# A change to a kernel

A Trainium2 kernel in raw Bass. Each change is traced through the code before it is run; then its result is given, and at the end why.

## The inputs

The reference program's inputs, by name, type and shape:

~~~text
L0_attn_x: float32 [8, 512, 128]
L0_attn_wq_w: float32 [128, 128]
L0_attn_wq_b: float32 [128]
L0_attn_wk_w: float32 [128, 128]
L0_attn_wk_b: float32 [128]
L0_attn_wv_w: float32 [128, 128]
L0_attn_wv_b: float32 [128]
L0_ffn_w1_w: float32 [512, 128]
L0_ffn_w1_s: float32 [512]
L0_ffn_w2_w: float32 [512, 128]
L0_ffn_w2_s: float32 [512]
L0_ffn_h1_w: float32 [512, 512]
L0_ffn_h1_s: float32 [512]
L0_ffn_h2_w: float32 [512, 512]
L0_ffn_h2_s: float32 [512]
L0_ffn_w3_w: float32 [128, 512]
L0_ffn_w3_s: float32 [128]
L1_attn_Wq: float32 [128, 128]
L1_attn_Wk: float32 [128, 128]
L1_attn_Wv: float32 [128, 128]
L1_attn_Wo: float32 [128, 128]
L1_ffn_w_gate: float32 [352, 128]
L1_ffn_w_up: float32 [352, 128]
L1_ffn_w_down: float32 [128, 352]
L2_attn_norm_w: float32 [128]
L2_attn_Wq: float32 [128, 128]
L2_attn_bq: float32 [128]
L2_attn_Wk: float32 [128, 128]
L2_attn_bk: float32 [128]
L2_attn_Wv: float32 [128, 128]
L2_attn_bv: float32 [128]
L2_attn_Wo: float32 [128, 128]
L2_attn_bo: float32 [128]
L2_ffn_wqkv: float32 [2, 128, 1536]
L2_ffn_q_scale: float32 [2, 64]
L2_ffn_k_scale: float32 [2, 64]
L2_ffn_wo: float32 [2, 512, 128]
L2_ffn_ln_g: float32 [2, 128]
L2_ffn_ln_b: float32 [2, 128]
L2_ffn_w1: float32 [2, 128, 682]
L2_ffn_b1: float32 [2, 682]
L2_ffn_w2: float32 [2, 341, 128]
L2_ffn_b2: float32 [2, 128]
L3_attn_Wk: float32 [32, 128]
L3_attn_Wv: float32 [32, 128]
L3_attn_Wq: float32 [32, 128]
L3_attn_Wo: float32 [128, 32]
L3_attn_ckw: float32 [32, 4]
L3_attn_ckb: float32 [32]
L3_attn_cvw: float32 [32, 4]
L3_attn_cvb: float32 [32]
L3_attn_cqw: float32 [32, 4]
L3_attn_cqb: float32 [32]
L3_attn_mW1: float32 [32, 32]
L3_attn_mW2: float32 [32, 32]
L3_attn_aW: float32 [32, 128]
L3_attn_ab: float32 [32]
L3_attn_eW: float32 [32, 128]
L3_attn_eb: float32 [32]
L3_attn_tW: float32 [32, 128]
L3_attn_tb: float32 [32]
L3_attn_norm_g: float32 [128]
L3_attn_gW: float32 [128, 128]
L3_attn_gb: float32 [128]
L3_ffn_w12: float32 [8, 512, 128]
L3_ffn_w3: float32 [8, 128, 256]
L3_ffn_gate_w: float32 [8, 128]
~~~

## The kernel

This version passes the check below. Parts that the changes do not touch are left out, as marked.

~~~python
from contextlib import ExitStack
import numpy as np
import concourse.bass as bass
from concourse import mybir
F32 = mybir.dt.float32
BF16 = mybir.dt.bfloat16
U32 = mybir.dt.uint32
U16 = mybir.dt.uint16
ALU = mybir.AluOpType
ACT = mybir.ActivationFunctionType
AX = mybir.AxisListType
P = 128
BATCH, T, D = 8, 512, 128
NT = T // P
H, HD = 16, 8
NG = H // 4
# ... lines 17 to 22 left out
E3, H3 = 8, 256
BELOW = 1.0 - 2.0 ** -22
NOW = 3
# ... lines 26 to 37 left out
    def do(self, ins):
        self.tick(ins)
        self.wait()
# ... lines 41 to 56 left out
def sbuf(nc, ctx, name, shape, dt=F32):
    NAMED[name] = NAMED.get(name, 0) + 1
    if NAMED[name] > 1:
        name = f"{name}_{NAMED[name]}"
    return ctx.enter_context(nc.sbuf_tensor(name, shape, dt))
def keep_busy(nc, K, bank, n):
    for _ in range(n):
        nc.tensor.matmul(K.ps[:, bank, :], K.identb[:, :], K.filler[:, :], start=True, stop=True)
# ... lines 65 to 71 left out
    ch.do(nc.vector.tensor_reduce(s, blocks(V), AX.X, ALU.max, apply_absolute_value=True))
# ... lines 73 to 92 left out
    for _ in fp4_blocks(nc, ch, values, q[:, :, :].rearrange("p c d -> p (c d)"), *scr, P, 9 * D):
# ... lines 94 to 110 left out
def prepare(nc, K, layer, beside=None, then=None, save=None):
# ... lines 112 to 114 left out
    beside = beside or Beside().start(nc)
# ... lines 116 to 118 left out
        then = then(shifted)
    bq = K.b2_q[:, 0:1] if rms else None
    bk = K.b2_k[:, 0:1] if rms else None
    with ExitStack() as tmp:
# ... lines 123 to 125 left out
        with nc.Block() as block:
            @block.sync
            def _(sp):
                if save:
                    sp.dma_start(*save).then_inc(K.factor_stored, 16)
                for m in range(2):
                    sp.wait_ge(parts_ready, m + 1)
                    sp.dma_start(K.parts_d[m].rearrange("i p t -> p i t"),
                                 parts[:, m, :, :]).then_inc(K.saved, 16)
                if save:
                    sp.wait_ge(K.factor_stored, 16)
# ... lines 137 to 190 left out
            def _(pool):
                n = 2 * NT if rms else NT
                pool.wait_ge(var_ready, n // NT)
                nc.gpsimd.tensor_tensor(K.rstd[:, 0:n], K.var[:, 0:n], K.neghalf[:, 0:n],
                                        ALU.pow).then_inc(rstd_ready, 1)
                if then:
                    then[3](pool)
# ... lines 198 to 232 left out
            def _(act):
                if rms:
                    act.wait_ge(xr_turned, NT)
                    nc.scalar.activation(K.xrT[:, :], K.ps[:, 7, :], ACT.Identity,
                                         scale=K.rmsw_col[:, 0:1]).then_inc(xrT_ready, 1)
                    shift[0](act)
                else:
                    act.wait_ge(turned, NT)
                    nc.scalar.activation(srcT[:, :], K.ps[:, 6, :], ACT.Identity).then_inc(xnT_ready, 1)
                for m, b in enumerate((bq, bk)):
                    act.wait_ge(projected, m + 1)
                    nc.scalar.activation(parts[:, m, 0, :], K.ps[:, 4 + m, :], ACT.Identity,
                                         bias=0.0 if b is None else b).then_inc(first, 1)
                if not rms:
                    beside.run(beside.on_scalar, -22)
                for m in range(2):
                    act.wait_ge(left, m + 1)
                    nc.scalar.activation(parts[:, m, 1, :], rest[:, m, :], ACT.Identity).then_inc(first, 1)
                if not rms:
                    beside.run(beside.on_scalar, -20)
                if then:
                    then[1](act)
def spread_loads(nc, K, engine, queries=True, keys=True):
    engine.wait_ge(K.saved, 32)
    for g in range(NG):
        heads = slice(4 * g, 4 * g + 4)
        part = lambda m: K.parts_d[m].rearrange("i (d h) t -> i d h t", d=HD)[:, :, heads, :]
        if keys:
            engine.dma_start(K.ks[72:74, heads, :], K.ones_d[:, heads, :]).then_inc(K.spread[g], 16)
        for i in range(3):
            rows = slice(24 * i, 24 * i + 24)
            if queries:
                engine.dma_start(K.qs[rows, heads, :],
                                 part(0)[i].unsqueeze(0).to_broadcast([3, HD, 4, T])).then_inc(K.spread[g], 16)
            if keys:
                engine.dma_start(K.ks[rows, heads, :], part(1)).then_inc(K.spread[g], 16)
class Beside:
    BEFORE = 0
# ... lines 271 to 277 stand in the diff
    scalar = vector = gpsimd = tensor
    def run(self, work, step=1 << 20):
        while self.due.setdefault(id(work), -(1 << 10)) <= step:
            self.due[id(work)] = next(work, 1 << 30)
    def start(self, nc):
        self.due, self.started = {}, True
        self.on_tensor, self.on_scalar = self.tensor(nc.tensor), self.scalar(nc.scalar)
        self.on_vector, self.on_gpsimd = self.vector(nc.vector), self.gpsimd(nc.gpsimd)
        return self
def attention(nc, K, causal, wo=None, bo=None, combine=True, beside=None, after_store=False,
# ... lines 288 to 290 left out
    QUADS, LAG, KR = 3, 12, 74
# ... lines 292 to 299 left out
    beside = beside or Beside()
    beside.first_read, beside.first_uses = reduced, PER * NG
    if not beside.started:
        beside.start(nc)
    scale = float(1.0 / np.sqrt(HD))
# ... lines 305 to 315 left out
        _, maxima, second, _, _ = at_step(s)
# ... lines 317 to 320 left out
    with ExitStack() as tmp:
# ... lines 322 to 326 left out
        with nc.Block() as block:
            @block.tensor
            def _(pe):
# ... lines 330 to 333 left out
                def first_scores(n):
# ... lines 335 to 344 left out
                    if causal:
                        n_heads = len(heads)
                        diagonal = K.ps[:, b, 0:n_heads * keys].rearrange("p (j k) -> p j k", k=keys)[:, :, keys - P:keys]
                        mm = nc.tensor.matmul(diagonal, K.identb[:, :],
# ... lines 349 to 351 left out
                def second_scores(m):
                    g, (k, j) = m // 16, divmod(m % 16, 4)
                    h, b = 4 * g + j, bank("second", m)
                    if m % 16 == 0:
# ... lines 356 to 363 stand in the diff
                    for g in maxima:
# ... lines 365 to 379 left out
                    for n, m in zip((first + [None, None])[0:2], (second + [None, None])[0:2]):
                        if n is not None:
                            first_scores(n)
                            if causal and beside.FILLERS_FROM <= s < LAG:
                                keep_busy(nc, K, 3, 2 if waits_first and n == first[0] and s else 1)
                        if m is not None:
                            second_scores(m)
                            if causal and s > 8 * NG + 1 and beside.KEEPS_BUSY:
                                keep_busy(nc, K, 0, 1)
# ... lines 389 to 399 stand in the diff
                        if g and k == 0:
                            pe.wait_ge(att_ready, g)
                        q0 = k * P if causal else 0
                        for j in range(4):
                            mm = nc.tensor.matmul(K.ps[32 * j:32 * j + 32, 5, q0:T], K.v32[:, k, 4 * g + j, :],
                                                  probs[:, 4 * (q % QUADS) + j, q0:T], start=(k == 0),
                                                  stop=(k == NT - 1), tile_position=(0, 32 * j))
                        mm.then_inc(weighed, 1)
                        if beside.LAST_FILLERS and q == 4 * NG - 1:
                            keep_busy(nc, K, bank("second", 4 * q + 1), beside.LAST_FILLERS[1])
                    if s in beside.FILLED:
                        keep_busy(nc, K, *beside.FILLED[s])
# ... lines 412 to 417 stand in the diff
                    mm.then_inc(att_turned, 1)
# ... lines 419 to 423 left out
                keep_busy(nc, K, 3, 8 if causal else 12)
            @block.scalar
            def _(act):
                for s in range(-beside.BEFORE, STEPS):
# ... lines 428 to 434 left out
                    for m in second:
# ... lines 436 to 439 left out
                        act.wait_ge(scored2, m + 1)
                        q0 = k * P if causal else 0
# ... lines 442 to 452 left out
                if wo is not None:
                    act.wait_ge(att_turned, 1)
                    act.wait_ge(oturned, NG)
                    nc.scalar.activation(oT[:, 0, :], K.ps[:, 0, :], ACT.Identity).then_inc(attT_ready, 1)
            @block.sync
            def _(sp):
                if after_store:
                    sp.wait_ge(K.late_landed, 16 * K.late_loads)
                if load:
                    sp.dma_start(*load).then_inc(K.pool[60], 16)
                if not fetched:
                    spread_loads(nc, K, sp)
                for g in range(NG):
                    sp.wait_ge(hi_ready, g + 1)
                    sp.wait_ge(lo_ready, g + 1)
                    for i in range(2):
                        sp.dma_start(K.qs[72 + i:73 + i, 4 * g:4 * g + 4, :], mparts[:, g % 2, i, :]).then_inc(rows, 16)
                    sp.wait_ge(rows, 32 * (g + 1))
                if load:
                    sp.wait_ge(K.pool[60], 16)
            @block.gpsimd
            def _(pool):
                if causal:
# ... lines 476 to 481 stand in the diff
                                                channel_multiplier=-1).then_inc(masked, 1)
                beside.run(beside.on_gpsimd)
# ... lines 484 to 534 left out
        K.clear(spread=True)
class TernaryFfn(Beside):
# ... lines 537 to 540 left out
        self.nc, self.K = nc, K
        self.hid, self.gelu_done, self.out_done, self.g_in, self.g_ready, self.tanh_done = K.pool[24:30]
        self.h = K.region
        self.g = sbuf(nc, ctx, "hid_b", [P, 4, T])
        self.gate, self.half = K.g[:, :, :], self.g[:, 0, :].rearrange("p (t d) -> p t d", t=NT)
    def tensor(self, pe):
        nc, K = self.nc, self.K
# ... lines 548 to 567 left out
    def scalar(self, act):
        nc, K = self.nc, self.K
        for layer, (s, dst) in enumerate(((K.s0_h1, self.g), (K.s0_h2, self.h))):
            for c in range(4):
# ... lines 572 to 574 left out
                nc.scalar.activation(dst[:, c, :], K.ps[:, 6 + n % 2, :], ACT.Gelu,
                                     scale=s[:, c:c + 1]).then_inc(self.gelu_done, 1)
# ... lines 577 to 580 left out
        nc, K = self.nc, self.K
# ... lines 582 to 590 left out
class Fp4Ffn(Beside):
# ... lines 592 to 598 left out
        self.nc, self.K = nc, K
        (self.vec, self.xq_ready, self.turned, self.xqT_ready, self.projected, self.silu_done, self.h_done,
         self.hq_ready, self.hturned, self.hT_ready, self.down, self.g_ready) = K.pool[24:36]
        self.tanh_done = K.pool[36]
# ... lines 603 to 608 left out
        self.half, self.gate = [self.hT[:, i, :].rearrange("p (t d) -> p t d", t=NT) for i in range(2)]
    def tensor(self, pe):
        nc, K = self.nc, self.K
# ... lines 612 to 625 left out
                             start=True, stop=True).then_inc(self.projected, 1)
        for c in range(3):
# ... lines 628 to 634 stand in the diff
            for t in range(NT):
                mm = nc.tensor.transpose(K.ps[0:n, 6 + c % 2, t * P:(t + 1) * P], self.h[:, t, c * P:c * P + n],
                                         K.ident[:, :])
            mm.then_inc(self.hturned, 1)
        for t in range(NT):
            yield self.DOWN_STEP + t
            if t == 0:
                pe.wait_ge(self.hT_ready, 3)
# ... lines 643 to 647 left out
    def scalar(self, act):
        nc, K = self.nc, self.K
# ... lines 650 to 663 left out
        nc.scalar.activation(self.half, K.ps[:, 7, :].rearrange("p (t d) -> p t d", t=NT), ACT.Tanh,
                             scale=0.5).then_inc(self.tanh_done, 1)
    def vector(self, dve):
        nc, K = self.nc, self.K
        ch = Chain(dve, self.vec)
        step = -self.BEFORE
        yield step
        for _ in fp4_blocks(nc, ch, K.xn[:, :, :].rearrange("p t d -> p (t d)"),
                            self.xq[:, :, :].rearrange("p t d -> p (t d)"), *self.scr, P, NT * D):
# ... lines 673 to 684 left out
        for _ in fp4_blocks(nc, ch, flat, flat, *self.scr, P, NT * I1):
# ... lines 686 to 692 left out
class LateExperts(Beside):
    def __init__(self, nc, K, early):
        self.nc, self.K = nc, K
# ... lines 696 to 700 left out
    UP = -22, -21, -10, -10, -4.5, -2.5
    DOWN = -9, -2, 1
    HID = -9.6, -9.6, -7.5, -5.5, -2.5, -1.5
    ADD = -2.9, -1.2, 1
    GATE, GATE_READ, SCORES, DONE = -20, -8.5, -1, 8
    def tensor(self, pe):
        nc, K = self.nc, self.K
# ... lines 708 to 744 left out
        nc, K = self.nc, self.K
# ... lines 746 to 752 left out
        nc, K = self.nc, self.K
        ch = Chain(dve, self.vec)
# ... lines 755 to 787 left out
        nc, K = self.nc, self.K
# ... lines 789 to 792 left out
class AllLateExperts(LateExperts):
    UP, HID = range(2 * (E3 - NOW)), range(2 * (E3 - NOW))
    DOWN = ADD = range(E3 - NOW)
# ... lines 796 to 800 left out
        nc, K = self.nc, self.K
# ... lines 802 to 805 left out
        nc, K = self.nc, self.K
# ... lines 807 to 809 left out
class MiddleExpert(Beside):
    EXPERT = NOW
    UP, READ = ((1.5, 2.5), (7.5, 9.5)), (5, 11)
    PRODUCTS, DOWN, OUT = (5, 11), (14.5, 16.5, 18.5, 20.5), 23
    def __init__(self, nc, K, slots):
        self.nc, self.K = nc, K
        self.h, self.gate, self.value = slots[0:2], slots[2], slots[3]
        (self.up, self.read, self.silu_done, self.hid_ready, self.out_done, self.scaled, self.used) = K.pool[17:24]
    def tensor(self, pe):
        nc, K = self.nc, self.K
# ... lines 820 to 837 left out
    def scalar(self, act):
        nc, K = self.nc, self.K
        for c in range(2):
# ... lines 841 to 846 left out
            nc.scalar.activation(self.h[c], K.ps[:, 6, :], ACT.Tanh, scale=0.5).then_inc(self.read, 1)
            nc.scalar.activation(self.gate, K.ps[:, 6, :], ACT.Identity, scale=0.5).then_inc(self.read, 1)
            nc.scalar.activation(self.value, K.ps[:, 7, :], ACT.Identity).then_inc(self.read, 1)
        yield self.OUT
        act.wait_ge(self.out_done, 1)
        for t in range(NT):
            nc.scalar.activation(self.gate[:, t * D:(t + 1) * D], K.ps[:, 6, t * P:(t + 1) * P], ACT.Identity,
                                 scale=K.pb[:, t, self.EXPERT:self.EXPERT + 1]).then_inc(self.scaled, 1)
    def gpsimd(self, pool):
        nc, K = self.nc, self.K
        for c in range(2):
            yield self.PRODUCTS[c]
            pool.wait_ge(self.read, 3 * c + 3)
            nc.gpsimd.tensor_tensor(self.h[c], self.h[c], self.gate, ALU.mult).then_inc(self.silu_done, 1)
            pool.wait_ge(self.silu_done, 3 * c + 1)
            nc.gpsimd.tensor_tensor(self.h[c], self.h[c], self.gate, ALU.add).then_inc(self.silu_done, 1)
            pool.wait_ge(self.silu_done, 3 * c + 2)
            nc.gpsimd.tensor_tensor(self.h[c], self.h[c], self.value, ALU.mult).then_inc(self.hid_ready, 1)
            if c == 0:
                pool.wait_ge(self.hid_ready, 1)
                pool.engine_nop().then_inc(self.silu_done, 1)
        yield self.OUT + 1
        pool.wait_ge(self.scaled, NT)
        pool.wait_ge(self.first_added, len(range(NOW + TAIL, E3)))
        y = K.y_experts[:, :, :].rearrange("p t d -> p (t d)")
# ... lines 872 to 879 stand in the diff
        (self.up, self.out_done, self.y_halved, self.vec, self.tanh_done, self.hid_ready, self.used,
         self.multiplied, self.added, self.f_ready) = K.pool[62:72]
    def tensor(self, pe):
        nc, K = self.nc, self.K
        for c in range(2):
# ... lines 885 to 910 stand in the diff
        nc.scalar.activation(self.slots[0], y, ACT.Tanh, scale=0.5).then_inc(self.y_halved, 1)
        nc.scalar.activation(self.slots[1], y, ACT.Identity, scale=0.5).then_inc(self.y_halved, 1)
    def vector(self, dve):
        nc, K = self.nc, self.K
        ch = Chain(dve, self.vec)
# ... lines 916 to 930 stand in the diff
        ch.wait()
        add.then_inc(self.used, 1)
    def gpsimd(self, pool):
        nc, K = self.nc, self.K
        yield self.DONE
        g = K.g[:, :, :].rearrange("p t d -> p (t d)")
        pool.wait_ge(self.y_halved, 2)
        nc.gpsimd.tensor_tensor(self.slots[0], self.slots[0], self.slots[1], ALU.mult).then_inc(self.multiplied, 1)
        pool.wait_ge(self.multiplied, 1)
        nc.gpsimd.tensor_tensor(self.slots[0], self.slots[0], self.slots[1], ALU.add).then_inc(self.added, 1)
        pool.wait_ge(self.added, 1)
        pool.wait_ge(self.factor_normed, 1)
        nc.gpsimd.tensor_tensor(g, g, self.slots[0], ALU.mult).then_inc(self.f_ready, 1)
def merged(*works):
    due = [next(w, None) for w in works]
    while any(d is not None for d in due):
# ... lines 947 to 949 left out
class Fp4ThenExperts(Fp4Ffn):
# ... lines 951 to 953 left out
    def __init__(self, nc, K, ctx, early):
        super().__init__(nc, K, ctx, early)
        self.experts = LateExperts(nc, K, early)
        parts = K.parts[:, :, :, :].rearrange("p m i t -> p (m i t)").bitcast(F32)
# ... lines 958 to 965 stand in the diff
        yield from merged(super().scalar(act), self.experts.scalar(act), self.middle.scalar(act),
                          self.tail.scalar(act))
    def vector(self, dve):
        yield from merged(super().vector(dve), self.experts.vector(dve), self.tail.vector(dve))
    def gpsimd(self, pool):
        yield from merged(self.experts.gpsimd(pool), self.middle.gpsimd(pool), self.tail.gpsimd(pool))
# ... lines 972 to 976 left out
            def _(pe):
                work.run(work.on_tensor)
            @block.scalar
            def _(act):
                work.run(work.on_scalar)
            @block.vector
            def _(dve):
                work.run(work.on_vector)
            @block.gpsimd
            def _(pool):
                work.run(work.on_gpsimd)
            @block.sync
            def _(sp):
                sp.wait_ge(work.f_ready, 1)
                sp.dma_start(K.fac_d[BATCH, :, :].rearrange("(t p) d -> p t d", p=P),
                             K.g[:, :, :]).then_inc(K.factor_stored, 16)
                for g in range(NG):
                    sp.wait_ge(K.spread[g], 7 * 16)
        K.clear(spread=True, factor=False)
def copy_shifted(nc, K, turned, shifted, bank, turns=1):
# ... lines 997 to 1074 left out
        ch = Chain(dve, vec)
# ... lines 1076 to 1138 left out
                def _(sp):
                    spread_loads(nc, K, sp)
# ... lines 1141 to 1288 left out
            def _(pool):
                nc.gpsimd.memset(probs[:, :, :, :, 0:64], 0.0).then_inc(zeroed, 1)
                for w in range(UNITS):
                    pool.wait_ge(inverted, w + 1)
                    x = probs[:, w % RING, :, :, 64:256].rearrange("p e t k -> p (e t) k")
                    nc.gpsimd.tensor_tensor(
                        x, x, inv[:, w % 2, :, :].rearrange("p e t -> p (e t)").unsqueeze(2).to_broadcast([P, 4, SPAN]),
                        ALU.mult).then_inc(scaled, 1)
                if L:
                    next_power(nc, K, pool)
        K.clear()
class Glu(Beside):
# ... lines 1301 to 1304 left out
        self.nc, self.K, self.L = nc, K, L
# ... lines 1306 to 1317 left out
        nc, K, L = self.nc, self.K, self.L
# ... lines 1319 to 1356 left out
        nc, K, L = self.nc, self.K, self.L
        self.shift_dve(dve)
        ch = Chain(dve, self.vec)
# ... lines 1360 to 1388 left out
        nc, K = self.nc, self.K
# ... lines 1390 to 1393 left out
    def scalar(self, act):
        nc, K, L = self.nc, self.K, self.L
# ... lines 1396 to 1400 left out
        for c in range(3):
            yield self.UP_STEP + 2 * c + 1
            n = self.rows[c]
            act.wait_ge(self.up, c + 1)
            if c == 2:
                act.wait_ge(self.hid_ready, 1)
            nc.scalar.activation(self.gl[0:n, c % 2, :], K.ps[0:n, self.up_banks[c % len(self.up_banks)][1], :],
# ... lines 1408 to 1414 stand in the diff
    LATE = 2
# ... lines 1416 to 1433 left out
        nc, K = self.nc, self.K
# ... lines 1435 to 1476 left out
        nc, K = self.nc, self.K
# ... lines 1478 to 1497 left out
    def vector(self, dve):
        yield from super().vector(dve)
        nc, K = self.nc, self.K
        ch = Chain(dve, self.vec2)
# ... lines 1502 to 1504 left out
        for step, t, i in self.steps(2, 3, 4, 5, 6):
# ... lines 1506 to 1524 left out
            elif i == 6:
                dve.wait_ge(self.rn_done, t + 1)
                scale = lambda m: nc.vector.tensor_tensor(
# ... lines 1528 to 1557 left out
        nc, K = self.nc, self.K
# ... lines 1559 to 1585 left out
    ch = Chain(dve, vec)
# ... lines 1587 to 1598 left out
    _, var_ready, rstd_ready = K.pool[64:67]
    pool.wait_ge(var_ready, 1)
    nc.gpsimd.tensor_tensor(K.rstd[:, 0:NT], K.var[:, 0:NT], K.neghalf[:, 0:NT], ALU.pow).then_inc(rstd_ready, 1)
class NextQkv(Beside):
    TURN, PROJECT, ADD, ROTATE, SUM, TURN_BACK, FIRST = 1, 3, (4, 5, 7, 8), 9, 11, 15, 15
    REST, SECOND, THIRD, GATES, GATED = 15, (17, 18), (19, 21), (20, 21, 26, 27), (22, 23, 27, 28)
    def __init__(self, nc, K, ctx, gate_landed=None):
        self.nc, self.K, self.gate_landed = nc, K, gate_landed
        (self.vec, self.turned, self.xnT_ready, self.projected, self.added, self.rotated, self.qk_turned, self.first,
         self.left, self.parts_ready, self.gate_up, self.silu_done, self.h_ready) = K.pool[38:51]
        self.xnT = sbuf(nc, ctx, "next_xnT", [P, T])
# ... lines 1610 to 1615 left out
        nc, K = self.nc, self.K
# ... lines 1617 to 1644 left out
    def scalar(self, act):
        nc, K = self.nc, self.K
# ... lines 1647 to 1658 left out
        for c in range(4):
# ... lines 1660 to 1663 left out
            nc.scalar.activation(self.a[:, c % 2, :], K.ps[:, 2 * (c % 2), :], ACT.Silu,
                                 scale=K.s0_1[:, c:c + 1]).then_inc(self.silu_done, 1)
    def vector(self, dve):
        nc, K = self.nc, self.K
        ch = Chain(dve, self.vec)
# ... lines 1669 to 1697 left out
        for step, gate, i in works:
# ... lines 1699 to 1719 left out
class GatedNorm(Beside):
    GATE, NORM = 20, 24
    def __init__(self, nc, K, glu):
        self.nc, self.K, self.glu = nc, K, glu
        self.silu_done, self.vec, self.var_ready, self.rstd_ready, self.xn_ready, self.turned, self.evac = K.pool[0:7]
    def tensor(self, pe):
        nc, K = self.nc, self.K
# ... lines 1727 to 1733 left out
        nc, K = self.nc, self.K
# ... lines 1735 to 1741 left out
        nc, K = self.nc, self.K
        ch = Chain(dve, self.vec)
# ... lines 1744 to 1760 left out
        nc, K = self.nc, self.K
# ... lines 1762 to 1767 left out
        K.xr = sbuf(nc, tmp, "xr", [P, NT, D])
        K.parts = sbuf(nc, tmp, "parts", [P, 2, 3, T], BF16)
# ... lines 1770 to 1772 left out
            def _(dve):
                normalise_next(nc, K, dve)
            @block.gpsimd
            def _(pool):
                next_power(nc, K, pool)
# ... lines 1778 to 1780 left out
            def _(pe):
                nxt.run(nxt.on_tensor)
            @block.scalar
            def _(act):
                nxt.run(nxt.on_scalar)
                spread_loads(nc, K, act, queries=False)
            @block.vector
            def _(dve):
                nxt.run(nxt.on_vector)
            @block.sync
            def _(sp):
                nxt.store_parts(sp)
                spread_loads(nc, K, sp, keys=False)
        K.clear()
def last_feed_forward(nc, K, ctx):
    gate_landed, reloaded = K.pool[60:62]
    with ExitStack() as tmp:
# ... lines 1798 to 1801 left out
        with nc.Block() as block:
            @block.tensor
            def _(pe):
                for s in range(STEPS):
                    if s == glu.UP_STEP + 2:
                        pe.wait_ge(nxt.added, NT)
# ... lines 1808 to 1813 stand in the diff
                    glu.run(glu.on_scalar, s)
                    norm.run(norm.on_scalar, s)
                    nxt.run(nxt.on_scalar, s)
            @block.vector
            def _(dve):
                for s in range(STEPS):
                    glu.run(glu.on_vector, s)
                    norm.run(norm.on_vector, s)
                    nxt.run(nxt.on_vector, s)
            @block.gpsimd
            def _(pool):
                for s in range(STEPS):
                    glu.run(glu.on_gpsimd, s)
                    norm.run(norm.on_gpsimd, s)
            @block.sync
            def _(sp):
                for i, (dst, src) in enumerate(K.w0_loads):
                    sp.dma_start(dst, src).then_inc(gate_landed if i < 2 else reloaded, 16)
                nxt.store_parts(sp)
                sp.wait_ge(gate_landed, 32)
                sp.wait_ge(reloaded, 16 * (len(K.w0_loads) - 2))
# ... lines 1835 to 1841 stand in the diff
        top = sbuf(nc, tmp, "top", [P, NT, 8])
        idx = sbuf(nc, tmp, "idx", [P, NT, 8], U32)
        idf = sbuf(nc, tmp, "idf", [P, NT, 8])
        ex = sbuf(nc, tmp, "ex", [P, NT])
        pr = sbuf(nc, tmp, "pr", [P, 2, NT])
        eq = sbuf(nc, tmp, "eq", [P, 2, NT, E3])
        pb, y = K.pb, K.y_experts
        a = sbuf(nc, tmp, "silu_a", [P, 2, T])
        h = sbuf(nc, tmp, "hid", [P, 2, 2, T])
        raw = sbuf(nc, tmp, "raw", [96, T + 3])
        conv = sbuf(nc, tmp, "conv", [96, T])
        aet = sbuf(nc, tmp, "aet", [96, T])
# ... lines 1854 to 1866 stand in the diff
                        pe.wait_ge(used, e)
# ... lines 1868 to 1872 left out
                for e in range(NOW):
                    for c in range(2):
                        n = 2 * e + c
                        if n >= 2:
                            pe.wait_ge(hid_ready, n - 1)
                        for m in range(2):
                            mm = nc.tensor.matmul(K.ps[:, 2 * (n % 2) + m, :],
# ... lines 1880 to 1885 stand in the diff
                        nc.tensor.matmul(K.ps[0:96, 4, :], K.w3_kvq[:, :], K.xnT[:, :], start=True, stop=True)
                        nc.tensor.matmul(K.ps[0:96, 5, :], K.w3_aet[:, :], K.xnT[:, :],
                                         start=True, stop=True).then_inc(projected, 1)
                down(NOW - 1)
# ... lines 1890 to 1903 stand in the diff
                        act.wait_ge(halved, 1)
                        nc.scalar.activation(aet[0:64, :], K.ps[0:64, 5, :], ACT.Tanh, bias=bias[0:64, 0:1],
                                             scale=0.5).then_inc(sig_half, 1)
                    if n == 3:
                        act.wait_ge(abs_ready, 1)
                        nc.scalar.activation(za[th, :], za[th, :], ACT.Exp, scale=-1.0).then_inc(exp_done, 1)
                act.wait_ge(exp_done, 1)
                nc.scalar.activation(za[th, :], za[th, :], ACT.Ln, bias=1.0).then_inc(ln_done, 1)
                act.wait_ge(conv_ready, 1)
                act.dma_start(K.kvq_d[b, :, :], conv[:, :]).then_inc(stored, 16)
                act.wait_ge(sig_done, 1)
                act.wait_ge(aet_ready, 1)
                act.dma_start(K.aet_d[b, :, :], aet[:, :]).then_inc(stored, 16)
# ... lines 1917 to 1923 stand in the diff
                                      ).then_inc(top_read, 1)
# ... lines 1925 to 1930 left out
                ch.tick(nc.vector.tensor_tensor(ex[:, :], top[:, :, 1], top[:, :, 0], ALU.subtract))
                ch.wait()
                nc.vector.tensor_copy(idf[:, :, :], idx[:, :, :]).then_inc(e_in, 1)
                def router():
                    dve.wait_ge(e_done, 1)
# ... lines 1936 to 1944 left out
                def add_out(e):
# ... lines 1946 to 1955 left out
                    i.then_inc(used, 1)
                    dve.wait_ge(used, e + 1)
                    ch.wait()
                def memory_part(e):
                    if e == 0:
                        dve.wait_ge(projected, 1)
# ... lines 1962 to 1981 stand in the diff
                        dve.wait_ge(silu_done, n + 1)
                        if c == 0 and e >= 2:
# ... lines 1984 to 1986 left out
                        nc.vector.scalar_tensor_tensor(h[:, e % 2, c, :], h[:, e % 2, c, :], 0.5,
                                                       K.ps[:, 2 * (n % 2) + 1, :], ALU.mult,
                                                       ALU.mult).then_inc(hid_ready, 1)
                    if e == 0:
                        router()
# ... lines 1992 to 2001 stand in the diff
                spread_loads(nc, K, sp)
                sp.wait_ge(stored, 48)
# ... lines 2004 to 2034 left out
        K = Kit(nc, ctx)
        K.ps = ctx.enter_context(nc.psum_tensor("banks", [P, 8, 512], F32))
        K.x_d = nc.dram_tensor("x_scratch", [BATCH, T, D], F32, kind="Internal").ap()
        K.fac_d = nc.dram_tensor("factor_scratch", [BATCH + 1, T, D], F32, kind="Internal").ap()
        K.parts_d = nc.dram_tensor("parts_scratch", [2, 3, H * HD, T], BF16, kind="Internal").ap()
        K.ones_d = nc.dram_tensor("ones_scratch", [2, H, T], BF16, kind="Internal").ap()
        K.kvq_d = nc.dram_tensor("kvq_scratch", [BATCH, 96, T], F32, kind="Internal").ap()
        K.aet_d = nc.dram_tensor("aet_scratch", [BATCH, 96, T], F32, kind="Internal").ap()
        def sb(name, shape, dt=F32, c=ctx):
            return sbuf(nc, c, name, shape, dt)
        K.ident = sb("ident", [P, P])
        K.neghalf = sb("neghalf", [P, 2 * NT * LH])
        K.stats = sb("stats", [P, NT, 6])
        K.mv = sb("mv", [P, NT, 2])
        K.var = sb("var", [P, 2 * NT])
        K.rstd = sb("rstd", [P, 2 * NT])
# ... lines 2051 to 2068 left out
    K.w0_qkv = whole("w0_qkv", loads=soon)
    K.b0_qkv = whole("b0_qkv", bc=True, loads=soon)
    shared = sb("shared", [P, 11 * T])
    K.w0_h1, K.w0_h2 = [shared[:, 4 * T * i:4 * T * (i + 1)].rearrange("p (k n) -> p k n", n=T) for i in range(2)]
    K.w0_1, K.w0_2 = shared[:, 8 * T:9 * T], shared[:, 9 * T:10 * T]
    K.w0_3 = shared[:, 10 * T:11 * T].rearrange("p (k n) -> p k n", n=D)
    K.w0_loads = [(K.w0_1, A["w0_1"][:, :]), (K.w0_2, A["w0_2"][:, :])] + [
        (t, A[n][:, :, :]) for t, n in ((K.w0_h1, "w0_h1"), (K.w0_h2, "w0_h2"), (K.w0_3, "w0_3"))]
    soon.extend(K.w0_loads)
    K.late_qT, K.late_kT = K.w0_h1, K.w0_h2
    late_v = [shared[:, (8 + t) * T:(9 + t) * T] for t in range(NT - 1)]
    K.s0_1, K.s0_2, K.s0_h1, K.s0_h2 = [whole(n, loads=soon) for n in ("s0_1", "s0_2", "s0_h1", "s0_h2")]
    K.s0_3 = whole("s0_3", bc=True, loads=soon)
    K.w1_q, K.w1_k, K.w1_v, K.w1_o = [whole(n) for n in ("w1_q", "w1_k", "w1_v", "w1_o")]
    K.w_gu = sb("w_gu", [P, 2 * I1])
    K.w_down = sb("w_down", [P, 3, D])
    K.w2_q, K.w2_k, K.w2_v, K.w2_ao = [whole(n) for n in ("w2_q", "w2_k", "w2_v", "w2_ao")]
    K.b2_q, K.b2_k = whole("b2_q"), whole("b2_k")
    K.rmsw_col = whole("rmsw_col", A["rmsw"].unsqueeze(1))
# ... lines 2088 to 2145 left out
            def _(sp):
                for loads, landed in ((first, first_landed), (soon, soon_landed), (late, K.late_landed)):
                    for dst, src in loads[0::2]:
                        sp.dma_start(dst, src).then_inc(landed, 16)
                sp.wait_ge(filled, 1)
                sp.dma_start(K.ones_d, ones[:, :, :]).then_inc(K.factor_stored, 16)
                sp.wait_ge(K.factor_stored, 16)
                sp.wait_ge(soon_landed, 16 * len(soon))
            @block.scalar
            def _(act):
                for loads, landed in ((first, first_landed), (soon, soon_landed), (late, K.late_landed)):
                    for dst, src in loads[1::2]:
                        act.dma_start(dst, src).then_inc(landed, 16)
            @block.gpsimd
            def _(pool):
                ch = Chain(pool, pvec)
                nc.gpsimd.memset(ones[:, :, :], 1.0).then_inc(filled, 1)
                nc.gpsimd.memset(K.filler[:, :], 1.0)
                ch.do(nc.gpsimd.memset(K.v32[:, :, :, :], 0.0))
                nc.gpsimd.memset(K.v32[:, :, :, HD:HD + 1], 1.0)
                nc.gpsimd.memset(K.neghalf[:, :], -0.5)
                nc.gpsimd.memset(K.xnT[:, :], 0.0)
                nc.gpsimd.memset(K.pb[:, :, :], 0.0)
                nc.gpsimd.memset(K.y_experts[:, :, :], 0.0)
            @block.vector
            def _(dve):
                ch = Chain(dve, vec)
                for pad in pads:
                    ch.do(nc.vector.memset(pad, 1.0))
                dve.wait_ge(first_landed, 16 * len(first))
                quantize_weights(nc, K, w4, q4, scr, ch, quantized)
                o = 0
                for t in (K.identb[:, :], K.mask_q[:, :], K.mask_k[:, :], *[K.mask_bands[:, i, :] for i in range(3)]):
                    n = t.shape[1]
                    nc.vector.tensor_copy(t, ct[:, o:o + n])
                    o += n
                for L in range(2):
                    for m, t in enumerate((K.cosq[L], K.sinq[L], K.cosk[L], K.sink[L])):
                        nc.vector.tensor_tensor(t[:, :, :], tabs[:, m, :, :],
                                                qks[:, L, m, :].unsqueeze(1).to_broadcast([P, NT, LD]), ALU.mult)
                dve.wait_ge(turned, len(turns))
                for _, _, ps, dst in turns:
                    nc.vector.tensor_copy(dst, ps).then_inc(copied, 1)
            @block.tensor
            def _(pe):
                pe.wait_ge(quantized, 1)
                for src, n, ps, _ in turns:
                    nc.tensor.transpose(ps, src, K.ident[0:n, 0:n]).then_inc(turned, 1)
# ... lines 2194 to 2292 left out
        def _(sp):
            sp.wait_ge(K.factor_stored, 16)
# ... lines 2295 to 2297 left out
        def _(sp):
            sp.dma_start(mean_w[:, :, :], nc.inline_tensor(mean, name="mean_c").ap()).then_inc(mean_in, 16)
            for b in (0, 4, 1, 5, 2, 6, 3, 7):
                sp.dma_start(aet[:, b, :], K.aet_d[b, :, :]).then_inc(aet_in[b % 4], 16)
            sp.wait_ge(wo_clear, 1)
            for i, (dst_, src) in enumerate(consts):
                sp.dma_start(dst_, src).then_inc(const_in, 16)
            sp.wait_ge(nth_ready, 1)
            for b in range(BATCH):
                sp.dma_start(x[:, b, :, :], K.x_d[b, :, :].rearrange("(t p) d -> p t d", p=P)).then_inc(x_in, 16)
                sp.dma_start(fac[:, b, :, :], K.fac_d[b + 1, :, :].rearrange("(t p) d -> p t d", p=P)).then_inc(x_in, 16)
            for i, (t, g) in enumerate(order):
                sp.wait_ge(y_done, i + 1)
                sp.dma_start(out[4 * g:4 * g + 4, t * P:(t + 1) * P, :].rearrange("j p d -> p j d"),
                             x[:, 4 * g:4 * g + 4, t, :]).then_inc(stored, 16)
            sp.wait_ge(stored, 16 * len(order))
# ... lines 2314 to 2876 left out
~~~

## The check

Each version is built for the chip and then run in the instruction-level simulator with its race detector on. The run must end, and the outputs must be finite and agree with the reference within bounds. A version can fail by a data race, a semaphore race, a deadlock, NaN or inf, wrong values, a read of memory that it has not written, or a refusal by the build. The simulator fills memory that was never written with NaN and refuses most reads of bytes that still belong to an earlier tile.

## Change 1, to the kernel above

~~~diff
--- before.py
+++ after.py
@@ -271,7 +271,9 @@
     KEEPS_BUSY = True
     FILLERS_FROM = 0
     FILLED = {}
+    bank_used = None
     LAST_FILLERS = None
+    MASKED_BY_TENSOR = 4 * NG
     started = False
     def tensor(self, pe):
         return iter(())
@@ -356,8 +358,13 @@
                         pe.wait_ge(rows, 32 * (g + 1))
                     bank_read("second", m)
                     q0 = k * P if causal else 0
-                    nc.tensor.matmul(K.ps[:, b, q0:T], K.ks[0:KR, h, k * P:(k + 1) * P], K.qs[0:KR, h, q0:T],
-                                     start=True, stop=True).then_inc(scored2, 1)
+                    on_tensor = causal and m // 4 >= beside.MASKED_BY_TENSOR
+                    mm = nc.tensor.matmul(K.ps[:, b, q0:T], K.ks[0:KR, h, k * P:(k + 1) * P], K.qs[0:KR, h, q0:T],
+                                          start=True, stop=not on_tensor)
+                    if on_tensor:
+                        mm = nc.tensor.matmul(K.ps[:, b, q0:q0 + P], K.identb[:, :], K.mask_k[:, :],
+                                              start=False, stop=True)
+                    mm.then_inc(scored2, 1)
                 beside.run(beside.on_tensor, -1)
                 for s in range(STEPS):
                     first, maxima, second, weigh, back = at_step(s)
@@ -389,11 +396,11 @@
                     for q in weigh:
                         g, k = divmod(q, NT)
                         if waits_first and q == 4 * NG - 1:
-                            keep_busy(nc, K, 0, 6)
+                            keep_busy(nc, K, 1, 6)
                         if beside.LAST_FILLERS and q == 4 * NG - 1:
                             pe.wait_ge(exped, 4 * q + 2)
                             keep_busy(nc, K, bank("second", 4 * q + 1), beside.LAST_FILLERS[0])
-                        if causal:
+                        if causal and q < beside.MASKED_BY_TENSOR:
                             pe.wait_ge(masked, q + 1)
                         else:
                             pe.wait_ge(exped, 4 * (q + 1))
@@ -412,6 +419,8 @@
                     beside.run(beside.on_tensor, s)
                 beside.run(beside.on_tensor)
                 if wo is not None:
+                    if beside.bank_used:
+                        pe.wait_ge(*beside.bank_used)
                     pe.wait_ge(att_ready, NG)
                     for t in range(NT):
                         mm = nc.tensor.transpose(K.ps[:, 0, t * P:(t + 1) * P], K.att[:, t, :], K.ident[:, :])
@@ -476,6 +485,8 @@
                     for q in range(4 * NG):
                         k = q % NT
                         beside.run(beside.on_gpsimd, LAG + 2 * q)
+                        if q >= beside.MASKED_BY_TENSOR:
+                            continue
                         pool.wait_ge(exped, 4 * (q + 1))
                         diagonal = probs[:, 4 * (q % QUADS):4 * (q % QUADS) + 4, k * P:(k + 1) * P]
                         nc.gpsimd.affine_select(diagonal, diagonal, [[0, 4], [1, P]], ALU.is_ge, 0.0, base=0,
@@ -628,7 +639,7 @@
             yield self.TURN_STEP + c
             if c == 0:
                 pe.wait_ge(self.hq_ready, 1)
-                pe.wait_ge(self.middle.scaled, NT)
+                pe.wait_ge(self.tail.hid_ready, 1)
             if c == 2:
                 pe.wait_ge(self.hT_ready, 1)
             n = min(P, I1 - c * P)
@@ -872,8 +883,10 @@
         nc.gpsimd.tensor_tensor(y, y, self.gate, ALU.add).then_inc(self.used, 1)
 class TailExpert(Beside):
     EXPERT = NOW + 1
-    UP, HID = ((32.2, 33.5), (36.2, 37.2)), (35, 39)
-    DOWN, ADD, DONE = (40.2, 41.2, 42.2, 43.2), 44.5, 45
+    UP, HID = ((26.5, 27.5), (32.2, 33.5)), (34, 35.5)
+    READ = 29, 35
+    BANKS = (6, 7), (0, 1)
+    DOWN, ADD, DONE = (37.2, 38.2, 39.2, 40.2), 42, 45
     def __init__(self, nc, K, slots):
         self.nc, self.K = nc, K
         self.slots = slots
@@ -885,26 +898,27 @@
             for m in range(2):
                 yield self.UP[c][m]
                 if c == 0 and m == 0:
+                    pe.wait_ge(self.middle_scaled, NT)
+                if c and m == 0:
                     pe.wait_ge(self.ffn.first_read, self.ffn.first_uses)
-                if c and m == 0:
-                    pe.wait_ge(self.hid_ready, 1)
-                nc.tensor.matmul(K.ps[:, m, :], K.w3_up[:, self.EXPERT, (2 * m + c) * P:(2 * m + c + 1) * P],
-                                 K.xnT[:, :], start=True, stop=True).then_inc(self.up, 1)
+                nc.tensor.matmul(K.ps[:, self.BANKS[c][m], :],
+                                 K.w3_up[:, self.EXPERT, (2 * m + c) * P:(2 * m + c + 1) * P], K.xnT[:, :],
+                                 start=True, stop=True).then_inc(self.up, 1)
         for t in range(NT):
             yield self.DOWN[t]
             if t == 0:
                 pe.wait_ge(self.hid_ready, 2)
-                pe.wait_ge(self.hT_ready, 3)
             for c in range(2):
-                mm = nc.tensor.matmul(K.ps[:, 6, t * P:(t + 1) * P], self.slots[c][:, t * P:(t + 1) * P],
+                mm = nc.tensor.matmul(K.ps[:, 0, t * P:(t + 1) * P], self.slots[c][:, t * P:(t + 1) * P],
                                       K.w3_down[:, self.EXPERT, c, :], start=(c == 0), stop=(c == 1))
         mm.then_inc(self.out_done, 1)
     def scalar(self, act):
         nc, K = self.nc, self.K
         for c in range(2):
-            yield self.HID[c]
+            yield self.READ[c]
             act.wait_ge(self.up, 2 * c + 2)
-            nc.scalar.activation(self.slots[c], K.ps[:, 0, :], ACT.Tanh, scale=0.5).then_inc(self.tanh_done, 1)
+            nc.scalar.activation(self.slots[c], K.ps[:, self.BANKS[c][0], :], ACT.Tanh,
+                                 scale=0.5).then_inc(self.tanh_done, 1)
         yield self.DONE
         act.wait_ge(self.used, 1)
         y = K.y_experts[:, :, :].rearrange("p t d -> p (t d)")
@@ -916,15 +930,16 @@
         for c in range(2):
             yield self.HID[c]
             dve.wait_ge(self.tanh_done, c + 1)
-            ch.do(nc.vector.scalar_tensor_tensor(self.slots[c], self.slots[c], 1.0, K.ps[:, 0, :], ALU.add, ALU.mult))
-            nc.vector.scalar_tensor_tensor(self.slots[c], self.slots[c], 0.5, K.ps[:, 1, :], ALU.mult,
+            gate, value = [K.ps[:, b, :] for b in self.BANKS[c]]
+            ch.do(nc.vector.scalar_tensor_tensor(self.slots[c], self.slots[c], 1.0, gate, ALU.add, ALU.mult))
+            nc.vector.scalar_tensor_tensor(self.slots[c], self.slots[c], 0.5, value, ALU.mult,
                                            ALU.mult).then_inc(self.hid_ready, 1)
         yield self.ADD
         dve.wait_ge(self.out_done, 1)
         dve.wait_ge(self.middle_used, 1)
         for t in range(NT):
             add = nc.vector.scalar_tensor_tensor(
-                K.y_experts[:, t, :], K.ps[:, 6, t * P:(t + 1) * P], K.pb[:, t, self.EXPERT:self.EXPERT + 1],
+                K.y_experts[:, t, :], K.ps[:, 0, t * P:(t + 1) * P], K.pb[:, t, self.EXPERT:self.EXPERT + 1],
                 K.y_experts[:, t, :], ALU.mult, ALU.add)
             if t < NT - 1:
                 ch.tick(add)
@@ -958,8 +973,9 @@
         slots = [parts[:, i * T:(i + 1) * T] for i in range(3)] + [self.xqT]
         self.middle, self.tail = MiddleExpert(nc, K, slots), TailExpert(nc, K, slots)
         self.middle.h_done, self.middle.first_added = self.h_done, self.experts.used
-        self.tail.hT_ready, self.tail.middle_used = self.hT_ready, self.middle.used
+        self.tail.middle_scaled, self.tail.middle_used = self.middle.scaled, self.middle.used
         self.tail.factor_normed, self.tail.ffn = self.experts.normed, self
+        self.bank_used = self.tail.used, 1
     def tensor(self, pe):
         yield from merged(super().tensor(pe), self.experts.tensor(pe), self.middle.tensor(pe), self.tail.tensor(pe))
     def scalar(self, act):
@@ -1408,7 +1424,8 @@
                                  ACT.Gelu, bias=K.b2_up[L][0:n, 3 + c:4 + c]).then_inc(self.gelu_done, 1)
 class GluThenQkv(Glu):
     KEEPS_BUSY = False
-    LAST_FILLERS = 5, 7
+    LAST_FILLERS = 3, 7
+    MASKED_BY_TENSOR = 8
     BACK_STEP, NORM_STEP, TURN_STEP, UP_STEP, DOWN_STEP, Y_STEP = 0, 1, 2, 3, 10, 15
     TURN_FILLERS = 10
     BANKS = ((6, 7), (6, 7), (0, 1), (6, 7))
@@ -1808,6 +1825,7 @@
                     glu.run(glu.on_tensor, s)
                     norm.run(norm.on_tensor, s)
                     nxt.run(nxt.on_tensor, s)
+                keep_busy(nc, K, 6, 8)
             @block.scalar
             def _(act):
                 for s in range(STEPS):
@@ -1835,7 +1853,8 @@
         K.clear()
 def experts(nc, K, b):
     (gated, vec, e_in, e_done, h12, silu_done, hid_ready, out_done, used, top_read, projected, raw_ready, conv_ready,
-     sig_done, abs_ready, exp_done, ln_done, aet_ready, stored, halved, sig_half) = K.pool[0:21]
+     sig_done, abs_ready, exp_done, ln_done, aet_ready, stored, halved, sig_half, tapped,
+     floored) = K.pool[0:23]
     th = slice(64, 96)
     with ExitStack() as tmp:
         sc = sbuf(nc, tmp, "sc", [P, NT, E3])
@@ -1854,13 +1873,10 @@
         zt = sbuf(nc, tmp, "zt", [96, T])
         za = sbuf(nc, tmp, "za", [96, T])
         bias = sbuf(nc, tmp, "bias_half", [64, 1])
+        tap = sbuf(nc, tmp, "tap", [96, T])
         with nc.Block() as block:
             @block.tensor
             def _(pe):
-                for t in range(NT):
-                    mm = nc.tensor.matmul(K.ps[:, 6, t * E3:(t + 1) * E3], K.xnT[:, t * P:(t + 1) * P],
-                                          K.w3_gate[:, :], start=True, stop=True)
-                mm.then_inc(gated, 1)
                 def down(e):
                     pe.wait_ge(hid_ready, 2 * e + 2)
                     if e:
@@ -1880,6 +1896,11 @@
                                                   K.w3_up[:, e, (2 * m + c) * P:(2 * m + c + 1) * P], K.xnT[:, :],
                                                   start=True, stop=True)
                         mm.then_inc(h12, 1)
+                        if n == 0:
+                            for t in range(NT):
+                                mm = nc.tensor.matmul(K.ps[:, 6, t * E3:(t + 1) * E3], K.xnT[:, t * P:(t + 1) * P],
+                                                      K.w3_gate[:, :], start=True, stop=True)
+                            mm.then_inc(gated, 1)
                     if e:
                         down(e - 1)
                     else:
@@ -1890,14 +1911,15 @@
                 keep_busy(nc, K, 0, 8)
             @block.scalar
             def _(act):
-                act.wait_ge(e_in, 1)
-                nc.scalar.activation(ex[:, :], ex[:, :], ACT.Exp).then_inc(e_done, 1)
                 for n in range(2 * NOW):
                     act.wait_ge(h12, n + 1)
                     if n >= 2:
                         act.wait_ge(hid_ready, n - 1)
                     nc.scalar.activation(a[:, n % 2, :], K.ps[:, 2 * (n % 2), :], ACT.Tanh,
                                          scale=0.5).then_inc(silu_done, 1)
+                    if n == 0:
+                        act.wait_ge(e_in, 1)
+                        nc.scalar.activation(ex[:, :], ex[:, :], ACT.Exp).then_inc(e_done, 1)
                     if n == 1:
                         act.wait_ge(projected, 1)
                         nc.scalar.activation(raw[:, 3:T + 3], K.ps[0:96, 4, :], ACT.Identity).then_inc(raw_ready, 1)
@@ -1917,7 +1939,7 @@
             @block.vector
             def _(dve):
                 ch = Chain(dve, vec)
-                nc.vector.memset(raw[:, 0:3], 0.0)
+                nc.vector.memset(raw[:, 0:3], 0.0).then_inc(raw_ready, 1)
                 nc.vector.tensor_scalar(bias[:, :], K.b3_aet[0:64, 0:1], 0.5, None, ALU.mult).then_inc(halved, 1)
                 dve.wait_ge(gated, 1)
                 nc.vector.tensor_copy(sc[:, :, :], K.ps[:, 6, 0:NT * E3].rearrange("p (t e) -> p t e", t=NT)
@@ -1962,20 +1984,6 @@
                         ch.do(nc.vector.tensor_scalar(zt[th, :], K.ps[64:96, 5, :], K.b3_aet[th, 0:1], None, ALU.add))
                         nc.vector.scalar_tensor_tensor(za[th, :], zt[th, :], -1.0, zt[th, :], ALU.mult,
                                                        ALU.max).then_inc(abs_ready, 1)
-                    if e == 1:
-                        dve.wait_ge(raw_ready, 1)
-                        ch.do(nc.vector.tensor_scalar(conv[:, :], raw[:, 0:T], K.conv_w[:, 0:1], K.conv_b[:, 0:1],
-                                                      ALU.mult, ALU.add))
-                        dve.wait_ge(sig_half, 1)
-                        nc.vector.tensor_scalar(aet[0:64, :], aet[0:64, :], 0.5, 0.5, ALU.mult,
-                                                ALU.add).then_inc(sig_done, 1)
-                    for k in {1: (1,), 2: (2, 3)}.get(e, ()):
-                        i = nc.vector.scalar_tensor_tensor(conv[:, :], raw[:, k:k + T], K.conv_w[:, k:k + 1],
-                                                           conv[:, :], ALU.mult, ALU.add)
-                        if k < 3:
-                            ch.do(i)
-                        else:
-                            i.then_inc(conv_ready, 1)
                 for e in range(NOW):
                     for c in range(2):
                         n = 2 * e + c
@@ -1992,10 +2000,30 @@
                     else:
                         add_out(e - 1)
                     memory_part(e)
-                dve.wait_ge(ln_done, 1)
-                nc.vector.scalar_tensor_tensor(aet[th, :], zt[th, :], 0.0, za[th, :], ALU.max,
-                                               ALU.add).then_inc(aet_ready, 1)
                 add_out(NOW - 1)
+            @block.gpsimd
+            def _(pool):
+                pool.wait_ge(raw_ready, 2)
+                nc.gpsimd.tensor_scalar(conv[:, :], raw[:, 0:T], K.conv_w[:, 0:1], K.conv_b[:, 0:1], ALU.mult,
+                                        ALU.add).then_inc(tapped, 1)
+                for k in range(1, 4):
+                    nc.gpsimd.tensor_scalar(tap[:, :], raw[:, k:k + T], K.conv_w[:, k:k + 1], None,
+                                            ALU.mult).then_inc(tapped, 1)
+                    pool.wait_ge(tapped, 2 * k)
+                    add = nc.gpsimd.tensor_tensor(conv[:, :], conv[:, :], tap[:, :], ALU.add)
+                    if k < 3:
+                        add.then_inc(tapped, 1)
+                        pool.wait_ge(tapped, 2 * k + 1)
+                    else:
+                        add.then_inc(conv_ready, 1)
+                pool.wait_ge(sig_half, 1)
+                nc.gpsimd.tensor_scalar(aet[0:64, :], aet[0:64, :], 0.5, 0.5, ALU.mult,
+                                        ALU.add).then_inc(sig_done, 1)
+                pool.wait_ge(abs_ready, 1)
+                nc.gpsimd.tensor_scalar(zt[th, :], zt[th, :], 0.0, None, ALU.max).then_inc(floored, 1)
+                pool.wait_ge(floored, 1)
+                pool.wait_ge(ln_done, 1)
+                nc.gpsimd.tensor_tensor(aet[th, :], zt[th, :], za[th, :], ALU.add).then_inc(aet_ready, 1)
             @block.sync
             def _(sp):
                 sp.dma_start(K.x_d[b, :, :].rearrange("(t p) d -> p t d", p=P), K.x[:, :, :]).then_inc(stored, 16)
~~~

### Trace

1. Hunks in order.
- `Beside`: `bank_used`, `MASKED_BY_TENSOR = 16`.
- `second_scores`: optional matmul of `mask_k` onto the diagonal block of bank `b`; `scored2`.
- Weighing: filler bank 0 to 1; the wait on `masked` or `exped` depends on q.
- A wait on `bank_used` before the transposes into bank 0.
- GpSimd mask loop skips q >= `MASKED_BY_TENSOR`; `masked`.
- `Fp4Ffn.tensor`: waits on `tail.hid_ready` instead of `middle.scaled`; banks 6, 7.
- `TailExpert`: new steps, banks (6,7) and (0,1), down product into bank 0, `hT_ready` wait removed.
- `Fp4ThenExperts`: `middle_scaled`, `bank_used = tail.used, 1`.
- `GluThenQkv`: 3 fillers, `MASKED_BY_TENSOR = 8`.
- `last_feed_forward`: fillers into bank 6.
- `experts`: `tapped`, `floored` (pool 21, 22), tile `tap`, gate matmuls and Exp moved, `raw_ready` gets two increments, convolution and `aet` finish move to GpSimd.

2. Tensor masking, counts. With 8, GpSimd masks q = 0..7 and `masked` ends at 8; PE waits `masked >= q + 1` only for q < 8. For q = 8..15 it waits `exped >= 4(q+1)`, 36 up to 64, the count the non-causal branch uses. m = 32 gives m // 4 = 8 = q, so both conditions cut at the same place. The skipped `pool.wait_ge(exped, ...)` guarded only the skipped select.

3. Tensor masking, accumulation. m = 32: k = 0, first matmul writes columns 0:512 with start and sets the bits; the second adds on 0:128. m = 63: k = 3, both write 384:512. The Trainium skill, "PSUM — Partial Sum Buffer", states that a matmul without the first flag adds where the bit is set, and that matmuls complete in program order, so `scored2` on the second covers both. Operands `identb` and `mask_k` are filled by the setup `tensor_copy`. Does `mask_k` hold the mask with keys on partitions? Its values and any earlier use are left out; the output here is [key, query], and the name pairs with `mask_q`.

4. Tail c = 0, banks 6 and 7. PE waits `middle_scaled >= 4`, which follows ScalarE's four reads of bank 6 at `OUT = 23`, and through the ScalarE FIFO order its earlier waits. Bank 7's last middle read increments `read`, consumed by GpSimd before `hid_ready`; the middle down matmuls that wait on it are left out. Tanh at step 29 writes `slots[0]`, last read by the middle down matmuls; `up >= 2` comes from later matmuls on PE, which closes that. VectorE at 34 reads banks 6 and 7 after `tanh_done >= 1`, and its last read raises `hid_ready` to 1. The Fp4 transposes into bank 6 wait for that, and it implies `middle.scaled` transitively.

5. Deadlock test on that wait. PE blocks at `TURN_STEP` for VectorE's step 34. That needs ScalarE step 29, which needs PE steps 26.5 and 27.5. `TURN_STEP` is left out. In the passing code the tail's down at 40.2 waited `hT_ready >= 3` on the same PE queue, so the turns lie before 40.2, and they wait for `hq_ready`, a long VectorE chain. STEPS is near 12 + 32. A turn before 27.5 or a VectorE wait on PE's post-turn work ahead of step 34 would hang; no printed line shows one.

6. Tail c = 1, banks 0 and 1. At 32.2 PE waits `first_read >= first_uses`, the wait that freed these banks before. ScalarE reads bank 0 at 35, VectorE reads 0 and 1 at 35.5 after `tanh_done >= 2`. Fillers `keep_busy(nc, K, 0, 1)` run for s > 33 when `KEEPS_BUSY` holds and would overwrite bank 0; the passing tail also held data in bank 0 from 32.2 to 39, with s > 33 inside that span, so this class must switch them off in lines left out. Down at 37.2 waits `hid_ready >= 2`, after all reads of both banks. Each t opens a group with start in its own 128 columns and closes it before the next t, so clearing bits harms no open group.

7. Bank 0 afterwards. VectorE reads it at 42 after `out_done`. The last-quad filler moved to bank 1, whose last read precedes `hid_ready >= 2`, waited at 37.2, before q = 15 is weighed near step 42. The transposes into bank 0 wait `tail.used >= 1`, raised by the last add; the other three are covered by `ch.wait()` before it is attached. The removed `hT_ready` wait guarded bank 6, which the down no longer touches.

8. `keep_busy(nc, K, 6, 8)` in `last_feed_forward` follows all PE work. Who still reads bank 6 then? `glu` may use (6,7); its readers, and those of `norm` and `nxt`, are left out.

9. `experts`, PE and ScalarE. Order on PE: h12(n=0), gate into bank 6, h12(n=1), projections. `down(0)` comes later and waits `hid_ready >= 2`, from VectorE after its `sc` copy. ScalarE: Tanh n = 0, wait `e_in`, Exp, Tanh n = 1. VectorE raises `e_in` before its loop, needing only `gated`. `router()` waits `e_done` after n = 1. No cycle forms.

10. `raw_ready` reaches 2 only with both the memset and the copy, and 2 is the only printed wait. The GpSimd loop: `tapped` 1 (conv), k = 1: 2, wait 2, add 3, wait 3; k = 2: 4, wait 4, add 5, wait 5; k = 3: 6, wait 6, add raises `conv_ready`. Each rewrite of `tap` follows the wait for the add that read it. Reads span `raw[:, 3:515]` at most, inside T + 3 = 515. All operands are SBUF, fp32, from partition 0.

11. `aet`. Rows 0:64 are rescaled after `sig_half`. `zt[th]` is overwritten after `abs_ready`, raised by its only reader. The final add waits `floored` and `ln_done`; both inputs start at partition 64, and max(zt, 0) + za equals the removed expression. ScalarE's waits on `conv_ready`, `sig_done`, `aet_ready` come after it has issued Ln, so GpSimd can finish. `tap` adds 2 KiB per partition; the total cannot be formed. Whether `K.clear()` resets pool 21 and 22 is left out; `MiddleExpert` draws them from the same pool.

12. Weighing. No printed line gives a certain fault. Possible ones: a bank 6 conflict from the new fillers, a hang at `TURN_STEP`, a wrongly oriented mask. The riskiest new printed access is the transpose into bank 0 over the tail's down result, closed by `pe.wait_ge(*beside.bank_used)`. The forecast is a pass.

Verdict before the run: it passes the check (chance of passing: 66 in 100).

### Result

The version failed with a data race.

~~~text
RaceCondition: Serialization hazard (Pool instruction with Q7 core 4 reading SBUF partitions 64-79 then Pool instruction with Q7 core 0 reading SBUF partitions 64-79): the earlier instruction is Pool instruction #105 and engine Pool is only synchronized with Pool instructions through #104 when the current instruction issues; two Q7 cores both reading, or both writing, the same 16 SBUF partitions at the same time can corrupt data and hang the Pool engine (seen on trn2 hardware). Make the Pool engine wait for the earlier instruction's completion before it issues the current one.
Earlier instruction:
I-5705 :  PL TensorTensor wait:S[sig21]>=6 out=[dt.float32@conv_set:[[512, 96], [1, 512]]] in=[dt.float32@conv_set:[[512, 96], [1, 512]], dt.float32@tap_set:[[512, 96], [1, 512]]] op=AluOpType.add  update:S[sig12]++1
Current instruction:
I-5709 :  PL TensorScalarPtr wait:S[sig14]>=1 out=[dt.float32@zt_set+32768:[[512, 32], [1, 512]]] in=[dt.float32@zt_set+32768:[[512, 32], [1, 512]], 0] op0=AluOpType.max reverse0=False op1=AluOpType.bypass reverse1=False apply_transpose=False is_tensor_scalar_addr=False is_scalar_tensor_tensor=False is_tensor_tensor_scan=False negate_second_output=False  update:S[sig22]++1
~~~

## Trying a fix

I-5705 is the k = 3 add into `conv[:, :]`: it waits sig21 (`tapped`) >= 6 and raises sig12 (`conv_ready`). I-5709 is the maximum on `zt[th, :]`: it waits sig14 (`abs_ready`) and raises sig22 (`floored`); its offset 32768 is 64 rows of 512. Q7 cores count from an operand's start partition, so core 4 serves partitions 64-79 of the 96-row add, and core 0 serves them in the maximum. `tapped >= 6` covers Pool only through #104, the k = 3 multiply. Neither `sig_half` nor `abs_ready` follows the add, #105. The change's new GpSimd block sets this off at `zt[th, :]`. Pool needs `conv_ready >= 1` before that line. Waiting there leaves the `aet[0:64, :]` rescale free: it starts at partition 0, so its core mapping agrees with the add's.

~~~diff
--- before.py
+++ after.py
@@ -2020,4 +2020,5 @@
                 nc.gpsimd.tensor_scalar(aet[0:64, :], aet[0:64, :], 0.5, 0.5, ALU.mult,
                                         ALU.add).then_inc(sig_done, 1)
+                pool.wait_ge(conv_ready, 1)
                 pool.wait_ge(abs_ready, 1)
                 nc.gpsimd.tensor_scalar(zt[th, :], zt[th, :], 0.0, None, ALU.max).then_inc(floored, 1)
~~~

`conv_ready` rises once, on the last add's completion, so Pool is then synchronized through #105. The unawaited rescale covers partitions 0-63 only, and the final add already waits `floored`. The increment precedes the wait in Pool's order and depends only on satisfied `tapped` waits, so no cycle forms; ScalarE's own wait for 1 is unaffected. No space is added. The remaining risk is a fault hidden in later blocks, such as the bank 6 fillers or the tail's turns. Chance of passing: 85 in 100.

The patched version passed the check.

The run confirms that Pool's wait on `conv_ready` closes the reported pair and that no further fault shows in the check; the patched version was not run on a chip. The patch cures the fault by ordering the k = 3 add's completion before the maximum. It gives up only their overlap; the rescale of `aet[0:64, :]` may still overlap either one, and the convolution stays on GpSimd. The printed block shows no second place to mend.

## Why change 1 failed

The deciding rule comes from the message: two Q7 cores may not both read, or both write, the same 16 partitions at once, even in different tensors. The Trainium skill, "GPSIMD Engine Reference", states that consecutive Pool instructions are no barrier between cores. Before the change these operations ran on VectorE, so no Q7 cores took part in them. The message reports that such an overlap can corrupt data and hang the Pool engine, as seen on trn2 hardware.

The trace in hindsight. Step 11 stopped too early. Its sentence "`zt[th]` is overwritten after `abs_ready`, raised by its only reader" is true, but the step checked only accesses to the same tensor and left open whether Pool instructions on different tensors need an order. Step 10's count of `tapped` ended at "add raises `conv_ready`" without asking whether Pool waits for it. The skill's warning that Pool instructions are no barrier between cores would have prompted the question.

The `tapped` counts (1 to 6) and the 515 columns recount correctly. Step 7's "the other three are covered by `ch.wait()` before it is attached" was false: `add.then_inc(self.used, 1)` marks an add already emitted, and `ch.wait()` comes after that add in VectorE's stream, so the wait does not hold back the increment. This plays no part in the reported fault. The code behind the three possible faults of step 12 stands unchanged in the patched version, which passed, so the check met none of them. Step 12's "No printed line gives a certain fault" was false under the message's rule: the printed GpSimd block held the fault, and step 12 looked for the risk in PSUM banks, step order and the mask instead.

To carry over. When a GpSimd operand starts at a different partition than an operand of an earlier Pool instruction (0, then 64), look for partitions that both instructions read, or both write, through different cores, even where the tensors differ. For each such pair, check that Pool waits for the earlier instruction's completion, on its own semaphore or on one raised after that completion, or that an explicit drain lies between the two. A wait on a semaphore that another engine raises without having waited for that Pool instruction does not supply that order.
